# A change to a kernel

A Trainium2 kernel in raw Bass. Each change is traced through the code before it is run; then its result is given, and at the end why.

## The kernel

This version passes the check below.

~~~python
from contextlib import ExitStack
import concourse.bass as bass
from concourse import mybir
F32 = mybir.dt.float32
F32R = mybir.dt.float32r
BF16 = mybir.dt.bfloat16
I32 = mybir.dt.int32
ALU = mybir.AluOpType
ACT = mybir.ActivationFunctionType
P = 128
B, NF, D, O = 512, 39, 16, 128
CTX, H1, H2 = 16, 512, 256
TILE = 128
TILES = B // TILE
PAIRS = NF * (NF + 1) // 2
KT = -(-PAIRS // P)
REM = PAIRS - (KT - 1) * P
LEAP = 32
R = 3 * NF
COLS = 512
GROUPS = TILE * D // COLS
GB = COLS // D
BB = P // D
SUB = GB // BB
MX = NF + 1
SELS = KT + 1
GS = TILES * GROUPS
M1, M2 = H1 // P, H2 // P
STEP = KT
BACK = STEP - 1
ROWS0 = 2 * NF
TURNED = R + BACK
WIN = BACK + NF + 2 * STEP
EARLY = 32
CHUNKS = 4
NR = 9
NL = 2
NE = 2
CH = GS * CHUNKS
SMALL = 1000
LOOK_S = 8
LOOK_P = SMALL // LOOK_S
def tiles_of(i):
    return (0,) if i == 0 else (2 * i - 1, 2 * i)
def right_index(c):
    return c // CHUNKS * (CHUNKS - 1) + max(c % CHUNKS - 1, 0)
def right_chunk(rc):
    return rc // (CHUNKS - 1) * CHUNKS + 1 + rc % (CHUNKS - 1)
def turns_first(q):
    return q % GROUPS == GROUPS - 1 and q < GS - 1
L2_SHARE = 6
def layer2_part(c):
    t, i = c // (GROUPS * CHUNKS) - 1, c % (GROUPS * CHUNKS) - (CHUNKS + 1)
    if t < 0 or t == TILES - 1 or i < 0:
        return None
    m0 = i * L2_SHARE
    return (t, m0, min(m0 + L2_SHARE, NF)) if m0 < NF else None
def mlp_tile(q):
    return q // GROUPS - 1 if q % GROUPS == GROUPS - 1 and q >= GROUPS else None
def turn_entries():
    tile = [[("tile", t, b) for b in range(4)] for t in range(TILES)]
    e = [[("e", q, 0)] for q in range(GS)]
    z = [[("z", q, j) for j in range(SUB)] for q in range(GS)]
    out = tile[0]
    for q in range(GS):
        out = out + (tile[q // GROUPS + 1] if turns_first(q) else []) + (z[q - 1] if q else []) + e[q]
    return out + z[GS - 1]
def field(m):
    return (m - BACK) % NF
def cin_tower(nc, A, out):
    ctx = ExitStack()
    with ctx:
        def sb(name, shape, dt=F32):
            return ctx.enter_context(nc.sbuf_tensor(name, shape, dt))
        def sem(name):
            return ctx.enter_context(nc.semaphore(name))
        def windows(ap, offset, *dims):
            return bass.AP(ap.tensor, ap.offset + offset, [ap.ap[0]] + [list(d) for d in dims])
        look = [f for f in range(NF) if A[f"tbl_{f}"].shape[0] == SMALL]
        NL1 = len(look)
        look_banks = [look[n:n + 4] for n in range(0, NL1, 4)]
        def gathered(t, f0, f1):
            return sum(1 for f in range(f0, f1) if t or f not in look)
        ident = sb("ident", [P, P])
        sel = sb("sel", [NF, SELS, P], BF16)
        pick = sb("pick", [NF, WIN], BF16)
        own = sb("own", [P, BB])
        onehot = sb("onehot", [P, SELS, WIN], BF16)
        wr = sb("wr", [R, KT, O])
        w1 = sb("w1", [P, NF, O])
        wt1 = sb("wt1", [P, 2, H1])
        wt1_ctx = sb("wt1_ctx", [CTX, H1])
        wt2 = sb("wt2", [P, M1, H2])
        wt3 = sb("wt3", [P, M2])
        b1 = sb("b1", [P, M1])
        b2 = sb("b2", [P, M2])
        ctx_t = sb("ctx_t", [CTX, B])
        ids = sb("ids", [P, TILES, NF], I32)
        emb = sb("emb", [P, NE, NF * D])
        ext = sb("ext", [P, D, P])
        turned = [sb(f"turned{p}", [TURNED, GROUPS, COLS]) for p in range(2)]
        left = [sb(f"left{p}", [R, COLS]) for p in range(NL)]
        prod0 = [sb(f"prod0{p}", [ROWS0, COLS]) for p in range(2)]
        right_all = sb("right", [P, NR * 2, COLS])
        right = [right_all[:, 2 * p:2 * p + 2, :] for p in range(NR)]
        x1_sb = [sb(f"x1_sb{p}", [P, SUB, O]) for p in range(2)]
        diag = [sb(f"diag{p}", [P, SUB, BB, MX]) for p in range(2)]
        z_all = sb("z_sb", [P, 2, MX, TILE])
        z_sb = [z_all[:, p] for p in range(2)]
        look_tbl = sb("look_tbl", [LOOK_P, NL1, LOOK_S, D])
        look_first = sb("look_first", [LOOK_P, 1], I32)
        look_first_f = sb("look_first_f", [LOOK_P, 1])
        ids_f = sb("ids_f", [P, NF])
        look_ids = sb("look_ids", [LOOK_P, NL1, TILE])
        r2_sb = sb("r2_sb", [P, TILE])
        h1_sb = sb("h1_sb", [P, M1, TILE])
        h2_sb = sb("h2_sb", [P, M2, TILE])
        y_sb = sb("y_sb", [1, B])
        from_ctx = sb("from_ctx", [P, M1, B])
        h1_sum = sb("h1_sum", [P, M1, TILE])
        warm = sb("warm", [1, 1])
        spare = right_all[:, :, :].rearrange("p a b -> p (a b)")
        w0 = spare[:, 0:KT * O]
        w0_mirror = spare[:, KT * O:2 * KT * O]
        look_hot = z_all[:, :, :, :].rearrange("p a m b -> p (a m b)")[0:LOOK_P, 0:LOOK_S * NL1 * TILE].rearrange(
            "p (s n b) -> p s n b", s=LOOK_S, b=TILE)
        w0_parts = sb("w0_parts", [P, KT, 2, O], F32R)
        place_all = sb("place", [P, 3, STEP * R], F32R)
        place = [place_all[:, p, :] for p in range(3)]
        bank = [ctx.enter_context(nc.psum_tensor(f"bank{n}", [P, 512], F32)) for n in range(8)]
        ps_x = bank[0:2]
        ps_turn = bank[2:5]
        ps_mlp = bank[5]
        ps_left = bank[6:8]
        ps_place = [bank[n][0:R, :].rearrange("r (k h o) -> r k h o", k=2, o=O) for n in range(4)]
        ps_look_ids = bank[4:7]
        ps_look = bank[4]
        ps_onehot = bank[7]
        ps_last1 = [bank[n][:, 0:TILE] for n in (6, 7, 0, 1)]
        ps_last2 = bank[2:2 + M2]
        ps_last_y = bank[4]
        turn_order = turn_entries()
        def turn_bank(*entry):
            return ps_turn[turn_order.index(entry) % 3]
        def x_bank(q):
            return ps_x[q % 2]
        s_ids = sem("s_ids")
        s_look_tbl = sem("s_look_tbl")
        s_look_first = sem("s_look_first")
        s_ids_f = sem("s_ids_f")
        s_look_ids = sem("s_look_ids")
        s_look_ids_sb = sem("s_look_ids_sb")
        s_look_hot = sem("s_look_hot")
        s_look = sem("s_look")
        s_look_emb = sem("s_look_emb")
        s_sel = sem("s_sel")
        s_ident = sem("s_ident")
        s_w0 = sem("s_w0")
        s_w1 = sem("s_w1")
        s_ctx_in = sem("s_ctx_in")
        s_wt = sem("s_wt")
        s_ps_onehot = sem("s_ps_onehot")
        s_onehot = sem("s_onehot")
        s_w0_sum = sem("s_w0_sum")
        s_w0_hi = sem("s_w0_hi")
        s_w0_lo = sem("s_w0_lo")
        s_twice = sem("s_twice")
        s_place = sem("s_place")
        s_placed = sem("s_placed")
        s_wr_a = sem("s_wr_a")
        s_wr_d = sem("s_wr_d")
        s_own = sem("s_own")
        s_ones = sem("s_ones")
        s_gather_early = [sem(f"s_gather_early{t}") for t in range(TILES)]
        s_gather = [sem(f"s_gather{t}") for t in range(TILES)]
        s_ext = sem("s_ext")
        s_ext_rest = sem("s_ext_rest")
        s_turn = sem("s_turn")
        s_turned_a = sem("s_turned_a")
        s_turned_d = sem("s_turned_d")
        s_left_in = [sem(f"s_left_in{p}") for p in range(NL)]
        s_right_in = [sem(f"s_right_in{p}") for p in range(NR)]
        s_left_ps = sem("s_left_ps")
        s_prod = sem("s_prod")
        s_l1 = sem("s_l1")
        s_x1 = sem("s_x1")
        s_m = sem("s_m")
        s_diag = sem("s_diag")
        s_z = sem("s_z")
        s_z_sb = sem("s_z_sb")
        s_r2 = sem("s_r2")
        s_r2_sb = sem("s_r2_sb")
        s_ctx = sem("s_ctx")
        s_from_ctx = sem("s_from_ctx")
        s_h1_sum = sem("s_h1_sum")
        s_h1 = sem("s_h1")
        s_h1_sb = sem("s_h1_sb")
        s_h2 = sem("s_h2")
        s_h2_sb = sem("s_h2_sb")
        s_y = sem("s_y")
        s_y_sb = sem("s_y_sb")
        s_out = sem("s_out")
        block = ctx.enter_context(nc.Block())
        @block.sync
        def _(sp):
            sp.dma_start(ids[:, :, :], A["ids"].rearrange("(t p) f -> p t f", p=P)).then_inc(s_ids, 16)
            sp.dma_start(ident[:, :], A["ident"]).then_inc(s_ident, 16)
            sp.dma_start(sel[:, :, :], A["sel"][0:NF, :, :].bitcast(BF16)).then_inc(s_sel, 16)
            for j0, j1, f0 in ((0, BACK, NF - BACK), (BACK, BACK + NF, 0), (BACK + NF, WIN, 0)):
                sp.dma_start(pick[:, j0:j1], A["sel_m"][0:NF, f0:f0 + j1 - j0].bitcast(BF16)).then_inc(s_sel, 16)
            sp.dma_start(w0, A["w0"].rearrange("p k o -> p (k o)")).then_inc(s_w0, 16)
            sp.dma_start(w0_mirror, A["w0_mirror"].rearrange("p k o -> p (k o)")).then_inc(s_w0, 16)
            for n, f in enumerate(look):
                sp.dma_start(look_tbl[:, n, :, :], A[f"tbl_{f}"].rearrange("(p s) d -> p s d", s=LOOK_S)).then_inc(s_look_tbl, 16)
            sp.dma_start(wt1_ctx[:, :], A["wt1_ctx"]).then_inc(s_ctx_in, 16)
            sp.dma_start(ctx_t[:, :], A["ctx_t"]).then_inc(s_ctx_in, 16)
            sp.dma_start(b1[:, :], A["b1"]).then_inc(s_ctx_in, 16)
            sp.dma_start(w1[:, :, :], A["w1"]).then_inc(s_w1, 16)
            sp.dma_start(wt1[:, :, :], A["wt1"]).then_inc(s_wt, 16)
            sp.dma_start(wt2[:, :, :], A["wt2"]).then_inc(s_wt, 16)
            sp.dma_start(wt3[:, :], A["wt3"]).then_inc(s_wt, 16)
            sp.dma_start(b2[:, :], A["b2"]).then_inc(s_wt, 16)
            def load_left(q):
                t, g = divmod(q, GROUPS)
                if q >= NL:
                    sp.wait_ge(s_left_ps, q - NL + 1)
                for i in range(3):
                    sp.dma_start(left[q % NL][i * NF:(i + 1) * NF, :],
                                 turned[t % 2][BACK + STEP * i:BACK + STEP * i + NF, g, :],
                                 ).then_inc(s_left_in[q % NL], 16)
            def load_right(c):
                q, i = divmod(c, CHUNKS)
                t, g = divmod(q, GROUPS)
                rc = right_index(c)
                if rc >= NR:
                    sp.wait_ge(s_l1, right_chunk(rc - NR) + 1)
                for n, k in enumerate(tiles_of(i)):
                    sp.dma_start(right[rc % NR][0:R, n, :], turned[t % 2][k:k + R, g, :]).then_inc(s_right_in[rc % NR], 16)
            for q in range(GS):
                if q % GROUPS == 0:
                    sp.wait_ge(s_turned_a, 2 * (q // GROUPS + 1))
                    sp.wait_ge(s_turned_d, 2 * (q // GROUPS + 1))
                load_left(q)
                for i in range(1, CHUNKS):
                    load_right(q * CHUNKS + i)
            sp.wait_ge(s_y_sb, TILES)
            sp.dma_start(out.rearrange("b o -> o b"), y_sb[:, :]).then_inc(s_out, 16)
            sp.wait_ge(s_out, 16)
        @block.gpsimd
        def _(pool):
            nc.gpsimd.iota(look_first[:, :], pattern=[[0, 1]], base=0, channel_multiplier=LOOK_S).then_inc(s_look_first, 1)
            pool.wait_ge(s_ids, 16)
            for t in range(TILES):
                if t >= NE:
                    pool.wait_ge(s_ext, 3 * (t - NE + 1))
                for f in range(NF):
                    if gathered(t, f, f + 1) == 0:
                        continue
                    nc.gpsimd.indirect_dma_start(
                        out=emb[:, t % NE, f * D:(f + 1) * D], out_offset=None, in_=A[f"tbl_{f}"],
                        in_offset=bass.IndirectOffsetOnAxis(ap=ids[:, t, f:f + 1], axis=0),
                    ).then_inc(s_gather_early[t] if f < EARLY else s_gather[t], 16)
        def take_turned(copy, t, b):
            return copy(turned[t % 2][:, :, :].rearrange("r g (j d b) -> r d (g j) b", d=D, b=BB)[:, b * 4:(b + 1) * 4, :, :],
                        turn_bank("tile", t, b)[0:TURNED, :].rearrange("r (d n b) -> r d n b", d=4, b=BB))
        @block.scalar
        def _(act):
            def extend(t):
                if t:
                    act.wait_ge(s_turn, 4 * t)
                fields = emb[:, t % NE, :].rearrange("p (f d) -> p d f", d=D)
                thrice = ext[:, :, BACK:TURNED].rearrange("p d (i f) -> p i d f", i=3)
                for f0, f1, there in ((0, EARLY, s_gather_early[t]), (EARLY, NF, s_gather[t])):
                    act.wait_ge(there, 16 * gathered(t, f0, f1))
                    nc.scalar.copy(thrice[:, :, :, f0:f1], fields[:, :, f0:f1].unsqueeze(1).to_broadcast([P, 3, D, f1 - f0]),
                                   ).then_inc(s_ext, 1)
                nc.scalar.copy(ext[:, :, 0:BACK], fields[:, :, NF - BACK:NF]).then_inc(s_ext, 1)
            def take_turned_a(t):
                for b in (0, 2):
                    act.wait_ge(s_turn, 4 * t + b + 1)
                    take_turned(nc.scalar.copy, t, b).then_inc(s_turned_a, 1)
            def take_left(q):
                act.wait_ge(s_left_in[q % NL], 48 * (q // NL + 1))
                if q >= 2:
                    act.wait_ge(s_prod, (q - 1) * CHUNKS)
                nc.scalar.copy(ps_left[q % 2][0:R, :], left[q % NL][0:R, :]).then_inc(s_left_ps, 1)
            def take_x1(q):
                act.wait_ge(s_l1, (q + 1) * CHUNKS)
                nc.scalar.copy(x1_sb[q % 2][:, :, :],
                               x_bank(q)[:, :].rearrange("p (j o) -> p j o", j=SUB)).then_inc(s_x1, 1)
            def take_z(q, j):
                act.wait_ge(s_z, q * SUB + j + 1)
                t, g = divmod(q, GROUPS)
                b0 = g * GB + j * BB
                nc.scalar.copy(z_sb[t % 2][:, :, b0:b0 + BB].rearrange("n m b -> n b m"),
                               turn_bank("z", q, j)[:, 0:BB * MX].rearrange("n (b m) -> n b m", m=MX)).then_inc(s_z_sb, 1)
            def take_r2(t):
                act.wait_ge(s_r2, t + 1)
                nc.scalar.copy(r2_sb[:, :], ps_mlp[:, 0:TILE]).then_inc(s_r2_sb, 1)
            def take_h1(t):
                act.wait_ge(s_h1_sum, t + 1)
                nc.scalar.activation(h1_sb[:, :, :], h1_sum[:, :, :], ACT.Relu).then_inc(s_h1_sb, 1)
            def take_h2(t):
                act.wait_ge(s_h2, t + 1)
                for m in range(M2):
                    last = nc.scalar.activation(h2_sb[:, m, :], ps_mlp[:, m * TILE:(m + 1) * TILE], ACT.Relu,
                                                bias=b2[:, m:m + 1])
                last.then_inc(s_h2_sb, 1)
            def take_y(t):
                act.wait_ge(s_y, t + 1)
                nc.scalar.copy(y_sb[:, t * TILE:(t + 1) * TILE], ps_mlp[0:1, 0:TILE]).then_inc(s_y_sb, 1)
            act.wait_ge(s_ids, 16)
            nc.scalar.copy(warm[:, :], ids[0:1, 0, 0:1])
            for n, fields in enumerate(look_banks):
                act.wait_ge(s_look_ids, NL1)
                nc.scalar.copy(look_ids[:, 4 * n:4 * n + len(fields), :],
                               ps_look_ids[n][0:LOOK_P, 0:len(fields) * TILE].rearrange("p (n b) -> p n b", b=TILE),
                               ).then_inc(s_look_ids_sb, 1)
            act.wait_ge(s_w0_sum, 1)
            nc.scalar.copy(w0_parts[:, :, 0, :], w0.rearrange("p (k o) -> p k o", o=O)).then_inc(s_w0_hi, 1)
            act.wait_ge(s_ctx_in, 16 * 3)
            for m in range(M1):
                act.wait_ge(s_ctx, m + 1)
                nc.scalar.activation(from_ctx[:, m, :], bank[m][:, :], ACT.Identity,
                                     bias=b1[:, m:m + 1]).then_inc(s_from_ctx, 1)
            act.wait_ge(s_look, 1)
            for n, f in enumerate(look):
                nc.scalar.copy(emb[:, 0, f * D:(f + 1) * D], ps_look[:, n * D:(n + 1) * D]).then_inc(s_look_emb, 1)
            act.wait_ge(s_look_emb, NL1)
            act.wait_ge(s_placed, 2 * KT)
            for n, ps in enumerate(ps_place):
                k0, k1 = 2 * n, min(2 * n + 2, KT)
                nc.scalar.copy(wr[:, k0:k1, :], ps[:, 0:k1 - k0, 0, :]).then_inc(s_wr_a, 1)
            extend(0)
            take_turned_a(0)
            take_left(0)
            act.wait_ge(s_wt, 16 * 4)
            for q in range(GS):
                for i in range(CHUNKS):
                    c = q * CHUNKS + i
                    if q > 0:
                        if i == 0:
                            take_x1(q - 1)
                    if i == 0 and turns_first(q):
                        extend(q // GROUPS + 1)
                        take_turned_a(q // GROUPS + 1)
                    if i == 1 and q < GS - 1:
                        take_left(q + 1)
                    if q > 0 and 1 <= i < 3:
                        take_z(q - 1, 2 * i - 2)
                        take_z(q - 1, 2 * i - 1)
                    before = layer2_part(c - 1) if c else None
                    if before and before[2] == NF:
                        take_r2(before[0])
                    t = mlp_tile(q)
                    if t is not None and i == 2:
                        take_h1(t)
                    if t is not None and i == 3:
                        take_h2(t)
                    if q and mlp_tile(q - 1) is not None and i == 0:
                        take_y(mlp_tile(q - 1))
            take_x1(GS - 1)
            take_y(TILES - 2)
            for j in range(SUB):
                take_z(GS - 1, j)
            take_r2(TILES - 1)
            for m in range(M1):
                act.wait_ge(s_h1, TILES - 1 + m + 1)
                nc.scalar.activation(h1_sb[:, m, :], ps_last1[m], ACT.Relu, bias=b1[:, m:m + 1]).then_inc(s_h1_sb, 1)
            for m in range(M2):
                act.wait_ge(s_h2, TILES - 1 + m + 1)
                nc.scalar.activation(h2_sb[:, m, :], ps_last2[m][:, 0:TILE], ACT.Relu,
                                     bias=b2[:, m:m + 1]).then_inc(s_h2_sb, 1)
            act.wait_ge(s_y, TILES)
            nc.scalar.copy(y_sb[:, B - TILE:B], ps_last_y[0:1, 0:TILE]).then_inc(s_y_sb, 1)
        @block.vector
        def _(dve):
            def take_turned_d(t):
                for b in (1, 3):
                    dve.wait_ge(s_turn, 4 * t + b + 1)
                    take_turned(nc.vector.tensor_copy, t, b).then_inc(s_turned_d, 1)
            def multiply(c):
                if c >= CH:
                    return
                q, i = divmod(c, CHUNKS)
                t, g = divmod(q, GROUPS)
                if i == 0:
                    dve.wait_ge(s_left_ps, q + 1)
                    if q >= 2:
                        dve.wait_ge(s_l1, (q - 2) * CHUNKS + 1)
                    nc.vector.tensor_tensor(prod0[q % 2][:, :], turned[t % 2][0:ROWS0, g, :], ps_left[q % 2][0:ROWS0, :],
                                            ALU.mult).then_inc(s_prod, 1)
                    return
                rc = right_index(c)
                dve.wait_ge(s_right_in[rc % NR], 32 * (rc // NR + 1))
                nc.vector.tensor_tensor(right[rc % NR][0:R], right[rc % NR][0:R],
                                        ps_left[q % 2][0:R, :].unsqueeze(1).to_broadcast([R, 2, COLS]),
                                        ALU.mult).then_inc(s_prod, 1)
            def spread(q, j):
                if j == 0:
                    dve.wait_ge(s_m, q + 1)
                if q >= 2:
                    dve.wait_ge(s_z, (q - 2) * SUB + j + 1)
                e_m = turn_bank("e", q, 0)[:, j * NF:(j + 1) * NF].unsqueeze(1)
                nc.vector.tensor_tensor(diag[q % 2][:, j, :, 0:NF], e_m.to_broadcast([P, BB, NF]),
                                        own[:, :].unsqueeze(2).to_broadcast([P, BB, NF]),
                                        ALU.mult).then_inc(s_diag, 1)
            def add_ctx(t):
                dve.wait_ge(s_h1, t + 1)
                nc.vector.tensor_tensor(h1_sum[:, :, :], ps_mlp[:, :].rearrange("p (m b) -> p m b", m=M1),
                                        from_ctx[:, :, t * TILE:(t + 1) * TILE], ALU.add).then_inc(s_h1_sum, 1)
            def meet(k2):
                r = P if k2 < KT - 1 else REM
                for n, (a, b) in enumerate(((0, k2 + 1), (k2 + 1, 0))):
                    e = 2 * k2 + n
                    if e >= 3:
                        dve.wait_ge(s_placed, e - 2)
                    to = place[e % 3][0:r, :]
                    last = nc.vector.tensor_tensor(to.rearrange("p (k i m) -> p k i m", k=STEP, i=3),
                                                   windows(onehot[0:r, a, :], BACK, (0, STEP), (STEP, 3), (1, NF)),
                                                   windows(ps_onehot[0:r, b * WIN:(b + 1) * WIN], 0,
                                                           (1, STEP), (0, 3), (1, NF)), ALU.mult)
                    if n:
                        last.then_inc(s_twice, 1)
                        dve.wait_ge(s_twice, k2 + 1)
                        last = nc.vector.tensor_tensor(to[:, BACK * R:BACK * R + NF], to[:, BACK * R:BACK * R + NF].bitcast(F32),
                                                       to[:, BACK * R:BACK * R + NF].bitcast(F32), ALU.subtract)
                    last.then_inc(s_place, 1)
            dve.wait_ge(s_ids, 16)
            nc.vector.tensor_copy(ids_f[:, :], ids[:, 0, :]).then_inc(s_ids_f, 1)
            dve.wait_ge(s_look_first, 1)
            nc.vector.tensor_copy(look_first_f[:, :], look_first[:, :]).then_inc(s_ids_f, 1)
            nc.vector.memset(ext[:, :, TURNED:P], 0.0).then_inc(s_ext_rest, 1)
            dve.wait_ge(s_ident, 16)
            nc.vector.tensor_reduce(own[:, :], ident[:, :].rearrange("p (d c) -> p c d", c=BB), mybir.AxisListType.X,
                                    ALU.add).then_inc(s_own, 1)
            dve.wait_ge(s_own, 1)
            for p in range(2):
                nc.vector.tensor_copy(diag[p][:, :, :, NF:MX],
                                      own[:, :].unsqueeze(1).unsqueeze(3).to_broadcast([P, SUB, BB, 1]),
                                      ).then_inc(s_ones, 1)
            dve.wait_ge(s_ps_onehot, 1)
            nc.vector.tensor_copy(onehot[:, :, :], ps_onehot[:, 0:SELS * WIN].rearrange("p (k f) -> p k f", f=WIN),
                                  ).then_inc(s_onehot, 1)
            dve.wait_ge(s_look_ids_sb, len(look_banks))
            dve.wait_ge(s_ids_f, 2)
            for n in range(LOOK_S):
                nc.vector.tensor_scalar(look_hot[:, n, :, :], look_ids[:, :, :], float(n), look_first_f[:, :],
                                        ALU.subtract, ALU.is_equal).then_inc(s_look_hot, 1)
            dve.wait_ge(s_w0, 16 * 2)
            nc.vector.tensor_tensor(w0, w0, w0_mirror, ALU.add).then_inc(s_w0_sum, 1)
            dve.wait_ge(s_onehot, 1)
            meet(0)
            dve.wait_ge(s_w0_hi, 1)
            dve.wait_ge(s_w0_sum, 1)
            nc.vector.tensor_tensor(w0_parts[:, :, 1, :], w0.rearrange("p (k o) -> p k o", o=O),
                                    w0_parts[:, :, 0, :].bitcast(F32), ALU.subtract).then_inc(s_w0_lo, 1)
            for k2 in range(1, KT):
                meet(k2)
            dve.wait_ge(s_placed, 2 * KT)
            for n, ps in enumerate(ps_place):
                k0, k1 = 2 * n, min(2 * n + 2, KT)
                dve.wait_ge(s_wr_a, n + 1)
                nc.vector.tensor_tensor(wr[:, k0:k1, :], wr[:, k0:k1, :], ps[:, 0:k1 - k0, 1, :], ALU.add).then_inc(s_wr_d, 1)
            take_turned_d(0)
            dve.wait_ge(s_from_ctx, M1)
            for c in range(3):
                multiply(c)
            for q in range(GS):
                for i in range(CHUNKS):
                    c = q * CHUNKS + i
                    if q > 0 and i == 0:
                        for j in range(SUB):
                            spread(q - 1, j)
                    if i == 0 and turns_first(q):
                        take_turned_d(q // GROUPS + 1)
                    if i == 2 and mlp_tile(q) is not None:
                        add_ctx(mlp_tile(q))
                    multiply(c + 3)
            for j in range(SUB):
                spread(GS - 1, j)
        @block.tensor
        def _(pe):
            def take_turn(*entry):
                e = turn_order.index(entry)
                if e >= 3:
                    kind, n, j = turn_order[e - 3]
                    if kind == "tile":
                        pe.wait_ge(s_turned_d if j % 2 else s_turned_a, 2 * n + j // 2 + 1)
                    elif kind == "e":
                        pe.wait_ge(s_diag, (n + 1) * SUB)
                    else:
                        pe.wait_ge(s_z_sb, n * SUB + j + 1)
                return turn_bank(*entry)
            def turn_tile(t):
                for b in range(4):
                    ps = take_turn("tile", t, b)
                    if b == 0:
                        pe.wait_ge(s_ext, 3 * (t + 1))
                    for d in range(4):
                        last = nc.tensor.transpose(ps[:, d * TILE:(d + 1) * TILE], ext[:, b * 4 + d, :], ident[:, :])
                    last.then_inc(s_turn, 1)
            def layer1(c):
                q, i = divmod(c, CHUNKS)
                x = x_bank(q)
                r = R if i else ROWS0
                if i == 0 and q >= 2:
                    pe.wait_ge(s_x1, q - 1)
                pe.wait_ge(s_prod, c + 1)
                for n, k in enumerate(tiles_of(i)):
                    prod = right[right_index(c) % NR][0:r, n, :] if i else prod0[q % 2][:, :]
                    for j in range(SUB):
                        last = nc.tensor.matmul(x[:, j * O:(j + 1) * O], prod[:, j * P:(j + 1) * P], wr[0:r, k, :],
                                                start=(k == 0 and j == 0), stop=(k == KT - 1 and j == SUB - 1))
                last.then_inc(s_l1, 1)
            def turn_e(q):
                t, g = divmod(q, GROUPS)
                ps = take_turn("e", q, 0)
                for j in range(SUB):
                    last = nc.tensor.transpose(ps[:, j * NF:(j + 1) * NF], turned[t % 2][0:NF, g, j * P:(j + 1) * P],
                                               ident[0:NF, 0:NF])
                last.then_inc(s_m, 1)
            def interact(q, j):
                if j == 0:
                    pe.wait_ge(s_x1, q + 1)
                pe.wait_ge(s_diag, q * SUB + j + 1)
                nc.tensor.matmul(take_turn("z", q, j)[:, 0:BB * MX], x1_sb[q % 2][:, j, :],
                                 diag[q % 2][:, j, :, :].rearrange("p b m -> p (b m)"),
                                 start=True, stop=True).then_inc(s_z, 1)
            def layer2(t, m0, m1):
                if m0 == 0:
                    pe.wait_ge(s_z_sb, (t + 1) * (GROUPS * SUB))
                    if t:
                        pe.wait_ge(s_y_sb, t)
                for m in range(m0, m1):
                    last = nc.tensor.matmul(ps_mlp[:, 0:TILE], w1[:, field(m), :], z_sb[t % 2][:, m, :],
                                            start=(m == 0), stop=(m == NF - 1))
                if m1 == NF:
                    last.then_inc(s_r2, 1)
            def hidden1(t):
                pe.wait_ge(s_r2_sb, t + 1)
                for m in range(M1):
                    o, w = ps_mlp[:, m * TILE:(m + 1) * TILE], slice(m * P, (m + 1) * P)
                    nc.tensor.matmul(o, wt1[:, 0, w], z_sb[t % 2][:, NF, :], start=True, stop=False)
                    last = nc.tensor.matmul(o, wt1[:, 1, w], r2_sb[:, :], start=False, stop=True)
                last.then_inc(s_h1, 1)
            def hidden2(t):
                pe.wait_ge(s_h1_sb, t + 1)
                for m in range(M2):
                    for c in range(M1):
                        last = nc.tensor.matmul(ps_mlp[:, m * TILE:(m + 1) * TILE], wt2[:, c, m * P:(m + 1) * P],
                                                h1_sb[:, c, :], start=(c == 0), stop=(c == M1 - 1))
                last.then_inc(s_h2, 1)
            def output(t):
                pe.wait_ge(s_h2_sb, t + 1)
                for c in range(M2):
                    last = nc.tensor.matmul(ps_mlp[0:1, 0:TILE], wt3[:, c:c + 1], h2_sb[:, c, :],
                                            start=(c == 0), stop=(c == M2 - 1))
                last.then_inc(s_y, 1)
            pe.wait_ge(s_ident, 16)
            pe.wait_ge(s_ids_f, 2)
            for n, f in enumerate(look):
                nc.tensor.matmul(ps_look_ids[n // 4][0:LOOK_P, n % 4 * TILE:(n % 4 + 1) * TILE],
                                 ids_f[:, f:f + 1].to_broadcast([P, LOOK_P]), ident[:, :],
                                 start=True, stop=True).then_inc(s_look_ids, 1)
            pe.wait_ge(s_sel, 16 * 4)
            for k in range(SELS):
                last = nc.tensor.matmul(ps_onehot[:, k * WIN:(k + 1) * WIN], sel[:, k, :], pick[:, :],
                                        start=True, stop=True)
            last.then_inc(s_ps_onehot, 1)
            pe.wait_ge(s_ctx_in, 16 * 3)
            for m in range(M1):
                nc.tensor.matmul(bank[m][:, :], wt1_ctx[:, m * P:(m + 1) * P], ctx_t[:, :],
                                 start=True, stop=True).then_inc(s_ctx, 1)
            pe.wait_ge(s_look_ids_sb, len(look_banks))
            pe.wait_ge(s_look_tbl, 16 * NL1)
            for i in range(LOOK_S):
                pe.wait_ge(s_look_hot, i + 1)
                for n in range(NL1):
                    last = nc.tensor.matmul(ps_look[:, n * D:(n + 1) * D], look_hot[:, i, n, :], look_tbl[:, n, i, :],
                                            start=(i == 0 and n == 0), stop=(i == LOOK_S - 1 and n == NL1 - 1))
            last.then_inc(s_look, 1)
            pe.wait_ge(s_from_ctx, M1)
            pe.wait_ge(s_w0_lo, 1)
            for e in range(2 * KT):
                k2 = e // 2
                r = P if k2 < KT - 1 else REM
                pe.wait_ge(s_place, e + 1)
                for k in range(KT):
                    last = nc.tensor.matmul(ps_place[k // 2][:, k % 2].rearrange("r h o -> r (h o)"),
                                            place[e % 3][0:r, k * R:(k + 1) * R],
                                            w0_parts[0:r, k2, :, :].rearrange("p h o -> p (h o)"),
                                            start=(e == 0 and k % 2 == 0),
                                            stop=(e == 2 * KT - 1 and (k % 2 == 1 or k == KT - 1)))
                last.then_inc(s_placed, 1)
            pe.wait_ge(s_ident, 16)
            pe.wait_ge(s_ext_rest, 1)
            pe.wait_ge(s_ones, 2)
            pe.wait_ge(s_wr_d, len(ps_place))
            turn_tile(0)
            pe.wait_ge(s_w1, 16)
            pe.wait_ge(s_wt, 16 * 4)
            for q in range(GS):
                if turns_first(q):
                    turn_tile(q // GROUPS + 1)
                for i in range(CHUNKS):
                    c = q * CHUNKS + i
                    layer1(c)
                    if q > 0 and 1 <= i < 3:
                        interact(q - 1, 2 * i - 2)
                        interact(q - 1, 2 * i - 1)
                    if i == 3:
                        turn_e(q)
                    part = layer2_part(c)
                    if part:
                        layer2(*part)
                    t = mlp_tile(q)
                    if t is not None:
                        if i == 1:
                            hidden1(t)
                        if i == 2:
                            hidden2(t)
                        if i == 3:
                            output(t)
            t = TILES - 1
            w1_part = [slice(m * P, (m + 1) * P) for m in range(M1)]
            for m in range(M1 - 1):
                nc.tensor.matmul(ps_last1[m], wt1_ctx[:, w1_part[m]], ctx_t[:, t * TILE:B], start=True, stop=False)
            for j in range(SUB):
                interact(GS - 1, j)
            nc.tensor.matmul(ps_last1[M1 - 1], wt1_ctx[:, w1_part[M1 - 1]], ctx_t[:, t * TILE:B], start=True, stop=False)
            layer2(t, 0, NF)
            for m in range(M1):
                nc.tensor.matmul(ps_last1[m], wt1[:, 0, w1_part[m]], z_sb[t % 2][:, NF, :], start=False, stop=False)
            pe.wait_ge(s_r2_sb, TILES)
            for m in range(M1):
                nc.tensor.matmul(ps_last1[m], wt1[:, 1, w1_part[m]], r2_sb[:, :], start=False, stop=True).then_inc(s_h1, 1)
            for m in range(M2):
                for c in range(M1):
                    if m == 0:
                        pe.wait_ge(s_h1_sb, TILES - 1 + c + 1)
                    last = nc.tensor.matmul(ps_last2[m][:, 0:TILE], wt2[:, c, m * P:(m + 1) * P], h1_sb[:, c, :],
                                            start=(c == 0), stop=(c == M1 - 1))
                last.then_inc(s_h2, 1)
            for c in range(M2):
                pe.wait_ge(s_h2_sb, TILES - 1 + c + 1)
                last = nc.tensor.matmul(ps_last_y[0:1, 0:TILE], wt3[:, c:c + 1], h2_sb[:, c, :],
                                        start=(c == 0), stop=(c == M2 - 1))
            last.then_inc(s_y, 1)
_TABLES = [f"tbl_{f}" for f in range(NF)]
def _places():
    return ([[(row, k)] for k in range(KT - 1) for row in range(P)]
            + [[(row + LEAP * place, KT - 1) for place in range(3)] for row in range(REM)])
def _left(row):
    low = 3 * LEAP
    return row % LEAP if row < low else LEAP + (row - low) % (NF - LEAP)
_PAIRS = [(m, n) for n in range(NF) for m in range(n + 1)]
def _first_order():
    return {place: pair for pair, places in zip(_PAIRS, _places()) for place in places}
def _shared_order():
    room = [[] for _ in range(NF)]
    for places in _places():
        room[_left(places[0][0])].append(places)
    taken = [[] for _ in range(NF)]
    def put(pair, tried):
        for m in pair:
            if m not in tried:
                tried.add(m)
                if len(taken[m]) < len(room[m]):
                    taken[m].append(pair)
                    return True
                for other in list(taken[m]):
                    if put(other, tried):
                        taken[m].remove(other)
                        taken[m].append(pair)
                        return True
        return False
    for pair in _PAIRS:
        placed = put(pair, set())
        assert placed
    return {place: (left, n if m == left else m) for left in range(NF)
            for (m, n), places in zip(taken[left], room[left]) for place in places}
def _laid_out(inputs):
    import numpy as np
    a = {name: np.ascontiguousarray(inputs[name]) for name in ["ids"] + _TABLES}
    c = {}
    w = np.asarray(inputs["L0_rec_W0"])
    orders = {"w0": _shared_order(), "w0f": _first_order()}
    for name, order in orders.items():
        rows = np.zeros((P, KT, O), w.dtype)
        mirror = np.zeros((P, KT, O), w.dtype)
        for (row, k), (m, n) in order.items():
            rows[row, k] = w[m * NF + n]
            if m != n:
                mirror[row, k] = w[n * NF + m]
        a[name], a[name + "_mirror"] = rows, mirror
    a["w1"] = np.ascontiguousarray(np.asarray(inputs["L0_rec_W1"]).reshape(NF, O, O).transpose(1, 0, 2))
    wt1 = np.asarray(inputs["W_top1"])
    a["wt1"] = np.ascontiguousarray(wt1[:2 * O].reshape(2, P, H1).transpose(1, 0, 2))
    a["wt1_ctx"] = np.ascontiguousarray(wt1[2 * O:])
    a["wt2"] = np.ascontiguousarray(np.asarray(inputs["W_top2"]).reshape(M1, P, H2).transpose(1, 0, 2))
    a["wt3"] = np.ascontiguousarray(np.asarray(inputs["W_top3"]).reshape(M2, P).T)
    a["b1"] = np.ascontiguousarray(np.asarray(inputs["b_top1"]).reshape(M1, P).T)
    a["b2"] = np.ascontiguousarray(np.asarray(inputs["b_top2"]).reshape(M2, P).T)
    a["ctx_t"] = np.ascontiguousarray(np.asarray(inputs["dense_ctx"]).T)
    one = 0x3F80
    sel = np.zeros((R, SELS, P), np.uint16)
    sel_first = np.zeros((R, 2 * KT, P), np.uint16)
    for part in range(3):
        for row in range(P):
            sel[part * NF + _left(row), 0, row] = one
        for (row, k), pair in orders["w0"].items():
            sel[part * NF + pair[1], k + 1, row] = one
        for (row, k), pair in orders["w0f"].items():
            sel_first[part * NF + pair[1], k, row] = one
            sel_first[part * NF + pair[0], KT + k, row] = one
    c["sel"], c["sel_first"] = sel, sel_first
    sel_m = np.zeros((R, NF), np.uint16)
    for row in range(R):
        sel_m[row, row % NF] = one
    c["sel_m"] = sel_m
    own = np.zeros((P, BB), np.float32)
    own[np.arange(P), np.arange(P) // D] = 1
    c["own"] = own
    c["ident"] = np.eye(P, dtype=np.float32)
    c["ident16"] = np.eye(P, dtype=np.uint16) * one
    a.update(c)
    return a
def kernel(**inputs):
    import concourse.bacc as _bacc
    from concourse.bass_utils import run_bass_kernel_spmd as _run
    nc = _bacc.Bacc("TRN2", target_bir_lowering=False, num_devices=1)
    arrays, args = {}, {}
    for name, a in _laid_out(inputs).items():
        arrays[f"in_{name}"] = a
        args[name] = nc.dram_tensor(f"in_{name}", a.shape, mybir.dt.from_np(a.dtype), kind="ExternalInput").ap()
    y = nc.dram_tensor("out_y", (B, 1), F32, kind="ExternalOutput").ap()
    cin_tower(nc, args, y)
    return _run(nc, [arrays], core_ids=[0]).results[0]["out_y"]
~~~

## The check

Each version is built for the chip and then run in the instruction-level simulator with its race detector on. The run must end, and the outputs must be finite and agree with the reference within bounds. A version can fail by a data race, a semaphore race, a deadlock, NaN or inf, wrong values, a read of memory that it has not written, or a refusal by the build. The simulator fills memory that was never written with NaN and refuses most reads of bytes that still belong to an earlier tile. The race detector takes semaphore waits and drains, with what follows from them, as order. Queue order serves between TensorE's matmuls and transposes, except in the row-tile case below; on another engine it does not order a compute instruction's write after an earlier compute instruction's read, whatever the distance. It also counts as data races, when nothing orders them, two engines on one PSUM bank and 32-partition quadrant, reads included; two matmuls from different row tiles of one tiling mode into one bank and quadrant; and two Pool instructions in which different Q7 cores both read or both write the same 16 partitions, the cores being counted from each operand's start partition. A wait on an engine's compute instruction covers its earlier compute instructions. Most reads of SBUF or PSUM bytes last written under another tensor's name are refused, padding included.

## Change 1, to the kernel above

~~~diff
--- before.py
+++ after.py
@@ -40,6 +40,7 @@
 SMALL = 1000
 LOOK_S = 8
 LOOK_P = SMALL // LOOK_S
+PARTS = 3
 def tiles_of(i):
     return (0,) if i == 0 else (2 * i - 1, 2 * i)
 def right_index(c):
@@ -97,7 +98,7 @@
         ctx_t = sb("ctx_t", [CTX, B])
         ids = sb("ids", [P, TILES, NF], I32)
         emb = sb("emb", [P, NE, NF * D])
-        ext = sb("ext", [P, D, P])
+        ext = sb("ext", [P, D, TURNED])
         turned = [sb(f"turned{p}", [TURNED, GROUPS, COLS]) for p in range(2)]
         left = [sb(f"left{p}", [R, COLS]) for p in range(NL)]
         prod0 = [sb(f"prod0{p}", [ROWS0, COLS]) for p in range(2)]
@@ -107,11 +108,14 @@
         diag = [sb(f"diag{p}", [P, SUB, BB, MX]) for p in range(2)]
         z_all = sb("z_sb", [P, 2, MX, TILE])
         z_sb = [z_all[:, p] for p in range(2)]
-        look_tbl = sb("look_tbl", [LOOK_P, NL1, LOOK_S, D])
         look_first = sb("look_first", [LOOK_P, 1], I32)
         look_first_f = sb("look_first_f", [LOOK_P, 1])
         ids_f = sb("ids_f", [P, NF])
-        look_ids = sb("look_ids", [LOOK_P, NL1, TILE])
+        z_room = [z_all[0:LOOK_P, p, :, :].rearrange("p m b -> p (m b)") for p in range(2)]
+        look_tbl = z_room[1][:, 0:NL1 * LOOK_S * D].rearrange("p (n s d) -> p n s d", s=LOOK_S, d=D)
+        look_ids = z_room[1][:, NL1 * LOOK_S * D:NL1 * (LOOK_S * D + TILE)].rearrange("p (n b) -> p n b", b=TILE)
+        look_parts = z_room[1][:, NL1 * (LOOK_S * D + TILE):NL1 * (LOOK_S * D + TILE) + NL1 * LOOK_S * PARTS * D // 2].bitcast(
+            BF16).rearrange("p (n s a d) -> p n s a d", s=LOOK_S, a=PARTS, d=D)
         r2_sb = sb("r2_sb", [P, TILE])
         h1_sb = sb("h1_sb", [P, M1, TILE])
         h2_sb = sb("h2_sb", [P, M2, TILE])
@@ -122,8 +126,7 @@
         spare = right_all[:, :, :].rearrange("p a b -> p (a b)")
         w0 = spare[:, 0:KT * O]
         w0_mirror = spare[:, KT * O:2 * KT * O]
-        look_hot = z_all[:, :, :, :].rearrange("p a m b -> p (a m b)")[0:LOOK_P, 0:LOOK_S * NL1 * TILE].rearrange(
-            "p (s n b) -> p s n b", s=LOOK_S, b=TILE)
+        look_hot = z_room[0][:, 0:LOOK_S * NL1 * TILE // 2].bitcast(BF16).rearrange("p (s n b) -> p s n b", s=LOOK_S, b=TILE)
         w0_parts = sb("w0_parts", [P, KT, 2, O], F32R)
         place_all = sb("place", [P, 3, STEP * R], F32R)
         place = [place_all[:, p, :] for p in range(3)]
@@ -149,6 +152,8 @@
         s_look_first = sem("s_look_first")
         s_ids_f = sem("s_ids_f")
         s_look_ids = sem("s_look_ids")
+        s_look_part = sem("s_look_part")
+        s_look_rest = sem("s_look_rest")
         s_look_ids_sb = sem("s_look_ids_sb")
         s_look_hot = sem("s_look_hot")
         s_look = sem("s_look")
@@ -174,7 +179,6 @@
         s_gather_early = [sem(f"s_gather_early{t}") for t in range(TILES)]
         s_gather = [sem(f"s_gather{t}") for t in range(TILES)]
         s_ext = sem("s_ext")
-        s_ext_rest = sem("s_ext_rest")
         s_turn = sem("s_turn")
         s_turned_a = sem("s_turned_a")
         s_turned_d = sem("s_turned_d")
@@ -316,6 +320,11 @@
                 nc.scalar.copy(look_ids[:, 4 * n:4 * n + len(fields), :],
                                ps_look_ids[n][0:LOOK_P, 0:len(fields) * TILE].rearrange("p (n b) -> p n b", b=TILE),
                                ).then_inc(s_look_ids_sb, 1)
+            act.wait_ge(s_look_tbl, 16 * NL1)
+            for i in range(PARTS):
+                if i:
+                    act.wait_ge(s_look_rest, i)
+                nc.scalar.copy(look_parts[:, :, :, i, :], look_tbl[:, :, :, :]).then_inc(s_look_part, 1)
             act.wait_ge(s_w0_sum, 1)
             nc.scalar.copy(w0_parts[:, :, 0, :], w0.rearrange("p (k o) -> p k o", o=O)).then_inc(s_w0_hi, 1)
             act.wait_ge(s_ctx_in, 16 * 3)
@@ -323,9 +332,6 @@
                 act.wait_ge(s_ctx, m + 1)
                 nc.scalar.activation(from_ctx[:, m, :], bank[m][:, :], ACT.Identity,
                                      bias=b1[:, m:m + 1]).then_inc(s_from_ctx, 1)
-            act.wait_ge(s_look, 1)
-            for n, f in enumerate(look):
-                nc.scalar.copy(emb[:, 0, f * D:(f + 1) * D], ps_look[:, n * D:(n + 1) * D]).then_inc(s_look_emb, 1)
             act.wait_ge(s_look_emb, NL1)
             act.wait_ge(s_placed, 2 * KT)
             for n, ps in enumerate(ps_place):
@@ -430,7 +436,6 @@
             nc.vector.tensor_copy(ids_f[:, :], ids[:, 0, :]).then_inc(s_ids_f, 1)
             dve.wait_ge(s_look_first, 1)
             nc.vector.tensor_copy(look_first_f[:, :], look_first[:, :]).then_inc(s_ids_f, 1)
-            nc.vector.memset(ext[:, :, TURNED:P], 0.0).then_inc(s_ext_rest, 1)
             dve.wait_ge(s_ident, 16)
             nc.vector.tensor_reduce(own[:, :], ident[:, :].rearrange("p (d c) -> p c d", c=BB), mybir.AxisListType.X,
                                     ALU.add).then_inc(s_own, 1)
@@ -447,6 +452,12 @@
             for n in range(LOOK_S):
                 nc.vector.tensor_scalar(look_hot[:, n, :, :], look_ids[:, :, :], float(n), look_first_f[:, :],
                                         ALU.subtract, ALU.is_equal).then_inc(s_look_hot, 1)
+            for i in range(PARTS - 1):
+                dve.wait_ge(s_look_part, i + 1)
+                if i == 0:
+                    dve.wait_ge(s_look_tbl, 16 * NL1)
+                nc.vector.tensor_tensor(look_tbl[:, :, :, :], look_tbl[:, :, :, :], look_parts[:, :, :, i, :],
+                                        ALU.subtract).then_inc(s_look_rest, 1)
             dve.wait_ge(s_w0, 16 * 2)
             nc.vector.tensor_tensor(w0, w0, w0_mirror, ALU.add).then_inc(s_w0_sum, 1)
             dve.wait_ge(s_onehot, 1)
@@ -457,6 +468,12 @@
                                     w0_parts[:, :, 0, :].bitcast(F32), ALU.subtract).then_inc(s_w0_lo, 1)
             for k2 in range(1, KT):
                 meet(k2)
+                if k2 == 2:
+                    dve.wait_ge(s_look, 1)
+                    for n, f in enumerate(look):
+                        nc.vector.tensor_reduce(emb[:, 0, f * D:(f + 1) * D],
+                                                ps_look[:, n * PARTS * D:(n + 1) * PARTS * D].rearrange("b (a d) -> b d a", d=D),
+                                                mybir.AxisListType.X, ALU.add).then_inc(s_look_emb, 1)
             dve.wait_ge(s_placed, 2 * KT)
             for n, ps in enumerate(ps_place):
                 k0, k1 = 2 * n, min(2 * n + 2, KT)
@@ -498,8 +515,16 @@
                     if b == 0:
                         pe.wait_ge(s_ext, 3 * (t + 1))
                     for d in range(4):
-                        last = nc.tensor.transpose(ps[:, d * TILE:(d + 1) * TILE], ext[:, b * 4 + d, :], ident[:, :])
+                        last = nc.tensor.transpose(ps[0:TURNED, d * TILE:(d + 1) * TILE], ext[:, b * 4 + d, :], ident[:, :])
                     last.then_inc(s_turn, 1)
+            def keep_on(t):
+                for there, n0, n1 in ((s_gather_early[t], gathered(t, 0, EARLY) - 5, gathered(t, 0, EARLY)), (s_gather[t], 0, gathered(t, EARLY, NF) - 1)):
+                    for n in range(n0, n1):
+                        pe.wait_ge(there, 16 * (n + 1))
+                        for m in range(3):
+                            nc.tensor.matmul(ps_mlp[:, :], w0_parts[:, 0, 0, :],
+                                             w0_parts[:, 2 * m:2 * m + 2, :, :].rearrange("p k h o -> p (k h o)"),
+                                             start=True, stop=True)
             def layer1(c):
                 q, i = divmod(c, CHUNKS)
                 x = x_bank(q)
@@ -573,11 +598,12 @@
                 nc.tensor.matmul(bank[m][:, :], wt1_ctx[:, m * P:(m + 1) * P], ctx_t[:, :],
                                  start=True, stop=True).then_inc(s_ctx, 1)
             pe.wait_ge(s_look_ids_sb, len(look_banks))
-            pe.wait_ge(s_look_tbl, 16 * NL1)
+            pe.wait_ge(s_look_part, PARTS)
             for i in range(LOOK_S):
                 pe.wait_ge(s_look_hot, i + 1)
                 for n in range(NL1):
-                    last = nc.tensor.matmul(ps_look[:, n * D:(n + 1) * D], look_hot[:, i, n, :], look_tbl[:, n, i, :],
+                    last = nc.tensor.matmul(ps_look[:, n * PARTS * D:(n + 1) * PARTS * D], look_hot[:, i, n, :],
+                                            look_parts[:, n, i, :, :].rearrange("p a d -> p (a d)"),
                                             start=(i == 0 and n == 0), stop=(i == LOOK_S - 1 and n == NL1 - 1))
             last.then_inc(s_look, 1)
             pe.wait_ge(s_from_ctx, M1)
@@ -594,14 +620,16 @@
                                             stop=(e == 2 * KT - 1 and (k % 2 == 1 or k == KT - 1)))
                 last.then_inc(s_placed, 1)
             pe.wait_ge(s_ident, 16)
-            pe.wait_ge(s_ext_rest, 1)
             pe.wait_ge(s_ones, 2)
             pe.wait_ge(s_wr_d, len(ps_place))
+            keep_on(0)
             turn_tile(0)
             pe.wait_ge(s_w1, 16)
             pe.wait_ge(s_wt, 16 * 4)
             for q in range(GS):
                 if turns_first(q):
+                    if q < GROUPS:
+                        keep_on(1)
                     turn_tile(q // GROUPS + 1)
                 for i in range(CHUNKS):
                     c = q * CHUNKS + i
~~~

### Trace

1. Diff, in order.
 - `PARTS = 3` is added.
 - `ext` shrinks from `[P, D, P]` to `[P, D, TURNED]`.
 - `look_tbl`, `look_ids` and new `look_parts` (BF16) become views of `z_all` half 1.
 - `look_hot` becomes a BF16 view of half 0.
 - Semaphores `s_look_part` and `s_look_rest` are added; `s_ext_rest` goes.
 - ACT gains three copies into `look_parts` and loses the copy from `ps_look` to `emb`.
 - DVE loses the `ext` memset and gains two in-place subtracts on `look_tbl` and, after `meet(2)`, reductions of `ps_look` (bank 4) into `emb`.
 - PE transposes into `ps[0:TURNED, ...]`; `keep_on(t)` waits on the gather semaphores and writes `ps_mlp` (bank 5).
 - The look matmuls use BF16 parts, and `keep_on` is called before `turn_tile(0)` and at one later tile turn.

2. Constants. PAIRS = 780, KT = 7, REM = 12, R = 117, BACK = 6, TURNED = 123, MX = 40, LOOK_P = 125, GROUPS = 4, SUB = 4, GS = 16.

3. Does the new `ext` leave a reader of columns 123 to 127? `extend` writes 0:6 and 6:123. The transpose has input [128, 123], identity [128, 128] and output [123, 128]. `take_turned` reads `[0:TURNED, :]`. Each later "e" or "z" use of those banks writes all 128 rows of what it reads. The memset and its wait had only the pad to serve, and `s_ones` still covers the earlier DVE work. This closes.

4. Do the views fit? A half holds 40*128 = 5120 words. Half 1 uses NL1*(128 + 128 + 192) = 448*NL1; half 0 uses 512*NL1. The old `look_hot` needed 1024*NL1 <= 10240, so NL1 <= 10, giving 4480 and 5120 words at most. `ps_look` takes 48*NL1 <= 480 of 512 columns. All views carry the name `z_sb`, so no read crosses a name.

5. Splitting loop. ACT copies part 0 after `s_look_tbl` and raises `s_look_part` to 1. DVE waits for 1, subtracts in place, and raises `s_look_rest` to 1. ACT waits for 1, copies part 1, and reaches 2. DVE waits for 2, which follows its own first subtract, so its reread of `look_tbl` is ordered. ACT waits for rest 2, copies part 2, and reaches 3. PE waits for 3. Three BF16 pieces hold an fp32 significand closely, and both matmul operands are BF16 with fp32 PSUM output. Values and order hold.

6. Can this loop deadlock? DVE reaches it after `look_hot`, needing `s_look_ids_sb`, which ACT raised before its loop, and `s_ps_onehot`, raised by PE before its `s_look_part` wait. Afterwards ACT needs `s_w0_sum`, raised by DVE next. PE needs all three parts and `look_hot`, both available, then `s_from_ctx` and `s_w0_lo`. DVE's `meet(1)` waits for `s_placed` 1, and PE reaches that once `s_w0_lo` is raised. `meet(2)` waits for 2 and 3, supplied by e = 1 and e = 2. `s_look` is raised before any place matmul. No cycle.

7. DVE reduction. Input per field is `b d a`, [128, 16, 3], summed over a into [128, 16]. Only one PSUM input is used. Bank 4 is free of PE writes until `turn_tile(0)`, which follows `s_wr_d`. ACT waits for `s_look_emb` = NL1 before `extend(0)`; gathers skip these fields in tile 0. The same wait, through DVE's wait for `s_look`, orders the PE reads of `look_parts` and `look_hot` before ACT's later writes of `z_sb`. This closes.

8. `keep_on` data. The stationary operand is `w0_parts[:, 0, 0, :]`, [128, 128]; moving k = 0:2, 2:4 and 4:6 gives 512 columns each. All rows were written by ACT and DVE, and `s_w0_lo` was waited for. The output is one full bank, 5, whose last reader, the `look_ids` copy, is covered by `s_look_ids_sb`. `turns_first` holds for q = 3, 7, 11; `q < GROUPS` leaves q = 3. The first `layer2_part` comes at c = 21, in q = 5, and starts with `start=(m == 0)`. No bank clash.

9. `keep_on` waits. For tile 1, `gathered(1, 0, 32)` is 32, so n runs 27 to 31 and waits for 448, 464, 480, 496 and 512. For `s_gather[1]` the count is 7 and n runs 0 to 5: 16, 32, 48, 64, 80 and 96. Who makes these increments? The Pool loop issues `indirect_dma_start(...).then_inc(s_gather_early[t] if f < EARLY else s_gather[t], 16)` with no wait between fields; for t = 0 and 1 even the `t >= NE` wait is absent. Thus seven DMAs of f = 32 to 38 may be in flight on `s_gather[t]` together.

10. Is `s_gather[1] >= 16` met by one fixed set of increments? The Trainium skill's DMA: Bandwidth & Descriptors page says the 16 engines post their +1 independently, that nothing orders DMAs across engines, and that with two DMAs sharing a semaphore a partial threshold can be filled by the later one's early completions. So 16 may be made of increments from f = 32, f = 33 and others. Only the total, 112, fixes the set, and that is what ACT waits for; `s_gather_early` is likewise waited for at its total by ACT. The new PE waits below the totals have no such property.

11. Does harmless use of these waits close it? The matmuls after them read `w0_parts`, not `emb`, so no data depends on them. The check nevertheless counts a wait that different increments can meet, and no line delays a later gather until PE has passed a partial wait. The other DMA waits in the kernel use totals of what can be in flight: 48 per left slot, 32 per right slot, 64 for `s_sel`. The suspicion stands. PE meets it in `keep_on(0)`, whose early waits start 64 below the final count.

12. Weighing. Space, aliasing, shapes, values, bank use and progress all close. The remaining fault is the set of partial waits on semaphores shared by unordered gathers, present on every schedule as an unordered choice of increments. It would be reported as a semaphore race rather than a data race. The residual doubt is whether the detector treats the Pool queue's gathers as completing in order. The forecast is C.

Verdict before the run: it fails with a semaphore race (chance of passing: 14 in 100).

### Result

The version failed with a semaphore race.

~~~text
SemaphoreRace: PE (I-1674) waits for semaphore $129 s_gather_early0 >= 336, which can be met by Pool (I-291) (incremented it to 16), Pool (I-294) (incremented it to 32), Pool (I-297) (incremented it to 48), Pool (I-300) (incremented it to 64), Pool (I-303) (incremented it to 80), Pool (I-306) (incremented it to 96), Pool (I-309) (incremented it to 112), Pool (I-312) (incremented it to 128), Pool (I-315) (incremented it to 144), Pool (I-318) (incremented it to 160), Pool (I-321) (incremented it to 176), Pool (I-324) (incremented it to 192), Pool (I-327) (incremented it to 208), Pool (I-330) (incremented it to 224), Pool (I-333) (incremented it to 240), Pool (I-336) (incremented it to 256), Pool (I-339) (incremented it to 272), Pool (I-342) (incremented it to 288), Pool (I-345) (incremented it to 304), Pool (I-348) (incremented it to 320), Pool (I-351) (incremented it to 336) and also by P
~~~

## Trying a fix

Step 10 found it: the printed wait, `s_gather_early0 >= 336`, is `keep_on(0)` with n = 20, below tile 0's total; the list's remainder is cut. Each gather PE paces on needs its own semaphore, early and late, in both tiles, and `extend` must wait for those too.

~~~diff
--- before.py
+++ after.py
@@ -179,4 +179,9 @@
         s_gather_early = [sem(f"s_gather_early{t}") for t in range(TILES)]
         s_gather = [sem(f"s_gather{t}") for t in range(TILES)]
+        def watched(t, f0, f1):
+            fields = [f for f in range(f0, f1) if t or f not in look]
+            return [] if t >= 2 else fields[-5:] if f0 == 0 else fields[:-1]
+        s_gather_one = {(t, f): sem(f"s_gather_one{t}_{f}") for t in range(2)
+                        for f in watched(t, 0, EARLY) + watched(t, EARLY, NF)}
         s_ext = sem("s_ext")
         s_turn = sem("s_turn")
@@ -264,5 +269,5 @@
                         out=emb[:, t % NE, f * D:(f + 1) * D], out_offset=None, in_=A[f"tbl_{f}"],
                         in_offset=bass.IndirectOffsetOnAxis(ap=ids[:, t, f:f + 1], axis=0),
-                    ).then_inc(s_gather_early[t] if f < EARLY else s_gather[t], 16)
+                    ).then_inc(s_gather_one.get((t, f), s_gather_early[t] if f < EARLY else s_gather[t]), 16)
         def take_turned(copy, t, b):
             return copy(turned[t % 2][:, :, :].rearrange("r g (j d b) -> r d (g j) b", d=D, b=BB)[:, b * 4:(b + 1) * 4, :, :],
@@ -276,5 +281,7 @@
                 thrice = ext[:, :, BACK:TURNED].rearrange("p d (i f) -> p i d f", i=3)
                 for f0, f1, there in ((0, EARLY, s_gather_early[t]), (EARLY, NF, s_gather[t])):
-                    act.wait_ge(there, 16 * gathered(t, f0, f1))
+                    act.wait_ge(there, 16 * (gathered(t, f0, f1) - len(watched(t, f0, f1))))
+                    for f in watched(t, f0, f1):
+                        act.wait_ge(s_gather_one[t, f], 16)
                     nc.scalar.copy(thrice[:, :, :, f0:f1], fields[:, :, f0:f1].unsqueeze(1).to_broadcast([P, 3, D, f1 - f0]),
                                    ).then_inc(s_ext, 1)
@@ -519,11 +526,10 @@
                     last.then_inc(s_turn, 1)
             def keep_on(t):
-                for there, n0, n1 in ((s_gather_early[t], gathered(t, 0, EARLY) - 5, gathered(t, 0, EARLY)), (s_gather[t], 0, gathered(t, EARLY, NF) - 1)):
-                    for n in range(n0, n1):
-                        pe.wait_ge(there, 16 * (n + 1))
-                        for m in range(3):
-                            nc.tensor.matmul(ps_mlp[:, :], w0_parts[:, 0, 0, :],
-                                             w0_parts[:, 2 * m:2 * m + 2, :, :].rearrange("p k h o -> p (k h o)"),
-                                             start=True, stop=True)
+                for f in watched(t, 0, EARLY) + watched(t, EARLY, NF):
+                    pe.wait_ge(s_gather_one[t, f], 16)
+                    for m in range(3):
+                        nc.tensor.matmul(ps_mlp[:, :], w0_parts[:, 0, 0, :],
+                                         w0_parts[:, 2 * m:2 * m + 2, :, :].rearrange("p k h o -> p (k h o)"),
+                                         start=True, stop=True)
             def layer1(c):
                 q, i = divmod(c, CHUNKS)
~~~

Each PE pacing wait now counts exactly one gather's 16 increments. `extend` waits for the remaining shared total and every watched gather, so `emb` stays covered. At most 22 semaphores are added to 72 kernel semaphores, within 256 unless the reserved range is large. No wait cycle appears, since Pool gathers tiles 0 and 1 without waiting for PE. The remaining risk is a fault that the race hid, in the BF16 views, the split loop or bank 5. Chance of passing: 85 in 100.

The patched version passed the check.

The pass confirms that one semaphore per paced gather removes the semaphore race; the patched version was not run on a chip. It cures the fault and keeps all the pacing matmuls: PE now waits for named gathers instead of a count. `extend` still waits for the same gathers as before, so no overlap of its copies is given up. The price is up to 22 semaphores. No run tested the early, late or tile 1 hunks alone.

## Why change 1 failed

The rule that decides the case is the one step 10 takes from the Trainium skill's DMA: Bandwidth & Descriptors page: a partial count on a semaphore that several DMAs in flight raise identifies no gather. In the passing kernel the gathers shared these semaphores too, but `extend` waited only for the total, `16 * gathered(t, f0, f1)`.

By the code only the checker objects: the matmuls behind the partial waits read `w0_parts` and write the scratch use of `ps_mlp`, and `turn_tile` still needs `s_ext` behind ACT's full waits. An early release alters only timing.

The trace in hindsight. Steps 9 to 11 decided it. Step 11's "64 below the final count" recounts from the code: the first early wait is four gathers of 16 below the total. Step 9's "seven DMAs of f = 32 to 38" holds for tile 1; for tile 0 it rests on unprinted table sizes. The result settles step 12's doubt: the detector does not take the Pool queue's gathers as completing in order. It also settles that a wait guarding no data is still refused. The patched version's pass bears out that the changed lines hid no second fault from the check.

To carry over. When a change adds a wait below the total on a semaphore that several DMAs raise without waits between them, check whether other increments can meet it, even if the wait only paces work and guards no data.
